# A change to a kernel

A Trainium2 kernel in raw Bass. Each change is traced through the code before it is run; then its result is given, and at the end why.

## The inputs

From the reference program:

~~~python
kernel_name = 'mk_seq_preln_d1_jaxref_r8_61f6dc'
_drawn_inputs = setup_inputs
def setup_inputs(seed: int=0):
    np.random.seed(seed)
    _w = jnp.asarray
    def _L0_attn_setup():
        import jax, jax.numpy as jnp
        import numpy as np
        N_HEADS = 16
        HEAD_DIM = 64
        ROPE_THETA = 10000.0
        EPS = 1e-06
        def _rmsnorm(x, w):
            rms = jnp.sqrt(jnp.mean(jnp.square(x), axis=-1, keepdims=True) + EPS)
            return x / rms * w
        def _rope(x, cos, sin):
            x1, x2 = jnp.split(x, 2, axis=-1)
            return jnp.concatenate([x1 * cos - x2 * sin, x1 * sin + x2 * cos], axis=-1)
        key = jax.random.key(seed)
        ks = jax.random.split(key, 3)
        B, T, C = (2, 256, 128)
        x = jax.random.normal(ks[0], (B, T, C), dtype=jnp.float32)
        wqkv = jax.random.normal(ks[1], (3 * N_HEADS * HEAD_DIM, C), dtype=jnp.float32) * C ** (-0.5)
        wo = jax.random.normal(ks[2], (C, N_HEADS * HEAD_DIM), dtype=jnp.float32) * (N_HEADS * HEAD_DIM) ** (-0.5)
        q_norm_w = jnp.ones((HEAD_DIM,), dtype=jnp.float32)
        k_norm_w = jnp.ones((HEAD_DIM,), dtype=jnp.float32)
        return {'x': x, 'wqkv': wqkv, 'wo': wo, 'q_norm_w': q_norm_w, 'k_norm_w': k_norm_w}
    _L0_attn_in = _L0_attn_setup()
    def _L0_ffn_setup():
        import math
        import jax, jax.numpy as jnp
        import numpy as np
        NUM_EXPERTS = 16
        TOP_K = 2
        CAPACITY_FACTOR = 1.25
        key = jax.random.key(seed)
        k1, k2, k3, k4 = jax.random.split(key, 4)
        d, dff, E = (128, 512, NUM_EXPERTS)
        x = jax.random.normal(k1, (4, 256, d), dtype=jnp.float32)
        router_w = jax.random.normal(k2, (E, d), dtype=jnp.float32) * d ** (-0.5)
        router_b = jnp.zeros((E,), dtype=jnp.float32)
        w1 = jax.random.normal(k3, (E, d, dff), dtype=jnp.float32) * 0.02
        b1 = jnp.zeros((E, dff), dtype=jnp.float32)
        w2 = jax.random.normal(k4, (E, dff, d), dtype=jnp.float32) * 0.02
        b2 = jnp.zeros((E, d), dtype=jnp.float32)
        return {'x': x, 'router_w': router_w, 'router_b': router_b, 'w1': w1, 'b1': b1, 'w2': w2, 'b2': b2}
    _L0_ffn_in = _L0_ffn_setup()
    _d = {'L0_attn_x': _L0_attn_in['x'], 'L0_attn_wqkv': _L0_attn_in['wqkv'], 'L0_attn_wo': _L0_attn_in['wo'], 'L0_attn_q_norm_w': _L0_attn_in['q_norm_w'], 'L0_attn_k_norm_w': _L0_attn_in['k_norm_w'], 'L0_ffn_router_w': _L0_ffn_in['router_w'], 'L0_ffn_router_b': _L0_ffn_in['router_b'], 'L0_ffn_w1': _L0_ffn_in['w1'], 'L0_ffn_b1': _L0_ffn_in['b1'], 'L0_ffn_w2': _L0_ffn_in['w2'], 'L0_ffn_b2': _L0_ffn_in['b2']}
    _x0 = _d['L0_attn_x']
    _d['L0_attn_x'] = jax.random.normal(jax.random.fold_in(jax.random.key(seed), 1), (8, 512, 128), dtype=_x0.dtype)
    del _x0
    return _d
def setup_inputs(seed=0):
    import zlib
    import numpy as np
    out = dict(_drawn_inputs(seed))
    spreads = {'L0_attn_q_norm_w': (1.0, 0.2),
     'L0_attn_k_norm_w': (1.0, 0.2),
     'L0_ffn_router_b': (0.0, 0.294),
     'L0_ffn_b1': (0.0, 0.455),
     'L0_ffn_b2': (0.0, 0.1)}
    factors = {}
    for name, (base, spread) in spreads.items():
        noise = np.random.default_rng([zlib.crc32(name.encode()), seed]).standard_normal(out[name].shape)
        drawn = base * np.exp(spread * noise) if base else spread * noise
        out[name] = jnp.asarray(drawn.astype(out[name].dtype))
    for name, factor in factors.items():
        out[name] = (out[name] * factor).astype(out[name].dtype)
    return out
~~~

## The kernel

This version passes the check below. Parts that the changes do not touch are left out, as marked.

~~~python
import concourse.bass as bass
from concourse import mybir
from contextlib import ExitStack
F32 = mybir.dt.float32
BF16 = mybir.dt.bfloat16
U32 = mybir.dt.uint32
ALU = mybir.AluOpType
ACT = mybir.ActivationFunctionType
AX = mybir.AxisListType
P = 128
B, T, C = 8, 512, 128
H, D = 16, 64
TPB = T // P
NT = B * TPB
NP = H // 2
UNITS = B * NP
QKV = 3 * P
E, F, TOPK = 16, 512, 2
FC = F // P
CAP = -(-5 * B * T * TOPK // (4 * E))
SJ = CAP // P
HALF = CAP // 2
SLOTS = E * CAP
RMS_EPS, LN_EPS = 1e-6, 1e-5
MASKED = -1e30
LOADS = 4
LAG = 2
PROB_OFF = [P * q * (q + 1) // 2 for q in range(TPB)]
PROB_COLS = P * TPB * (TPB + 1) // 2
PLAIN, PROJECT_OUT, ROUTE = "plain", "project_out", "route"
class Step:
    def __init__(self, number, parity, pair_before, batch, extra=PLAIN):
        self.number, self.parity, self.pair_before = number, parity, pair_before
        self.batch, self.extra = batch, extra
def attention_steps(eng):
    for s in range(-2, 3):
        yield Step(s, s % 2, (s - 1) % NP, 0)
    with eng.Fori(0, B - 1) as b:
        with eng.Fori(0, NP // 2 - 1) as it:
            for k in range(2):
                yield Step(b * 8 + it * 2 + (3 + k), (1 + k) % 2, it * 2 + (2 + k), b)
        yield Step(b * 8 + 9, 1, 0, b, PROJECT_OUT)
        yield Step(b * 8 + 10, 0, 1, b, ROUTE)
    for s in range(UNITS - 5, UNITS + 1):
        yield Step(s, s % 2, (s - 1) % NP, B - 1)
def has_unit(step, offset):
    return not isinstance(step.number, int) or 0 <= step.number + offset < UNITS
def has_tile(step, q, lag):
    return not isinstance(step.number, int) or 0 <= 4 * step.number + q - lag < 4 * UNITS
def tiles_of(t, batch):
    if isinstance(batch, int):
        return t[:, batch * TPB:(batch + 1) * TPB]
    return t[:, bass.ds(batch * TPB, TPB)]
def settle(eng, s_mark):
    eng.sem_inc(s_mark, 1)
def wait(eng, sem, value):
    if isinstance(value, int) and value <= 0:
        return
    eng.wait_ge(sem, value)
def build(nc, x_in, wqkv_in, wo_in, qw_in, kw_in, rw_in, rb_in, w1_in, b1_in, w2_in, b2_in, cos_in, sin_in, out):
    packed = nc.dram_tensor("packed", (SLOTS, C), F32, kind="Internal").ap()
    expert_out = nc.dram_tensor("expert_out", (SLOTS, C), F32, kind="Internal").ap()
# ... lines 63 to 65 left out
    with ExitStack() as ctx:
        def sb(name, shape, dt=F32):
            return ctx.enter_context(nc.sbuf_tensor(name, shape, dt))
        def psum(name, shape, dt=F32):
            return inner.enter_context(nc.psum_tensor(name, shape, dt))
        def sem(name):
            return ctx.enter_context(nc.semaphore(name))
        inner = ctx.enter_context(ExitStack())
        def sba(name, shape, dt=F32):
            return inner.enter_context(nc.sbuf_tensor(name, shape, dt))
# ... lines 76 to 78 left out
        logits = sb("logits", [P, NT, E])
        ident = sb("ident", [P, P])
        identb = sb("identb", [P, P], BF16)
        before = sb("before", [P, P], BF16)
# ... lines 83 to 95 left out
        cost = sba("cost", [P, TPB, D])
        sint = sba("sint", [P, TPB, D])
        wbuf = sba("wbuf", [P, 2, QKV])
        xbuf = sba("xbuf", [P, 2, T])
        raw = sba("raw", [P, 2, TPB, QKV])
        vbuf = sba("vbuf", [P, 2, TPB, P])
        sq = sba("sq", [P, TPB, 2 * P])
        ss = sba("ss", [P, TPB * 4])
        ssv = sba("ssv", [P, TPB * 4])
        rstd = sba("rstd", [P, TPB * 4])
        sc = sba("sc", [P, TPB, 2 * P])
        rot = sba("rot", [P, TPB, 2 * P])
        swp = sba("swp", [P, TPB, 2 * P])
        qkT = sba("qkT", [P, 2, 2, T])
        negm = sba("negm", [P, TPB, 2])
        psums = sba("psums", [P, TPB, 2])
        rinv = sba("rinv", [P, TPB, 2])
        prob = sba("prob", [P, 2, PROB_COLS])
        probT = sba("probT", [P, 2, TPB, T])
        outT = sba("outT", [P, NP, T])
        yT = sba("yT", [P, T])
        rw = sba("rw", [P, E])
        rb = sba("rb", [P, E])
        eps = sba("eps", [P, 2])
        xn2T = sba("xn2T", [P, TPB, P])
        bank_s = psum("bank_s", [P, 2, 2, 512])
        bank_t = psum("bank_t", [P, 2, 512])
        bank_o = psum("bank_o", [P, 512])
        bank_m = psum("bank_m", [P, 512])
        s_load = sem("s_load")
        s_tables = sem("s_tables")
        s_x = sem("s_x")
        s_const = sem("s_const")
        s_mark = sem("s_mark")
        s_tab = sem("s_tab")
        s_bn = sem("s_bn")
# ... lines 132 to 139 left out
        s_raw = sem("s_raw")
        s_probA = sem("s_probA")
        s_xn2 = sem("s_xn2")
        s_xn2T = sem("s_xn2T")
        s_router = sem("s_router")
        s_logits = sem("s_logits")
        s_v = [sem("s_v0"), sem("s_v1")]
        s_sq = sem("s_sq")
        s_ss = sem("s_ss")
        s_ssv = sem("s_ssv")
        s_rstd = sem("s_rstd")
        s_sc = sem("s_sc")
        s_cos = sem("s_cos")
        s_sin = sem("s_sin")
        s_rope = sem("s_rope")
        s_qkTp = sem("s_qkTp")
        s_qkT = sem("s_qkT")
        s_scores = sem("s_scores")
        s_negm = sem("s_negm")
        s_exp = sem("s_exp")
        s_rinv = sem("s_rinv")
        s_norm = sem("s_norm")
        s_pt = sem("s_pt")
        s_probT = sem("s_probT")
        s_pv = sem("s_pv")
        s_outT = sem("s_outT")
        s_y = sem("s_y")
        s_yT = sem("s_yT")
        s_yt = sem("s_yt")
        s_x2 = sem("s_x2")
        s_zero = sem("s_zero")
        s_fill = sem("s_fill")
        def qk_heads(t):
            return t[:, :, :].rearrange("p t (a d) -> p t a d", d=D)
        def by_head(t):
            return t[:, :, :].rearrange("p t (a h d) -> p (t a) h d", a=2, h=2)
        def table(t):
            return t[:, :, :, :].rearrange("p t a d -> p (t a) d")
        def prob_tile(h, q):
            return prob[:, h, PROB_OFF[q]:PROB_OFF[q] + (q + 1) * P]
        with nc.Block() as block:
            @block.sync
            def _(sp):
                sp.dma_start(x[:, 0:TPB, :], x_tiles[:, 0, :, :]).then_inc(s_x, 16)
                for dst, src in ((cost[:, :, :], cos_in), (sint[:, :, :], sin_in),
                                 (normw[:, 0, :], qw_in.rearrange("(a d) -> a d", a=1).to_broadcast([P, D])),
                                 (normw[:, 1, :], kw_in.rearrange("(a d) -> a d", a=1).to_broadcast([P, D]))):
                    sp.dma_start(dst, src).then_inc(s_tables, 16)
                for dst, src in ((wqkv[:, :, :], wqkv_in), (wo[:, :, :], wo_in), (rw[:, :], rw_in),
                                 (rb[:, :], rb_in.rearrange("(a n) -> a n", a=1).to_broadcast([P, E]))):
                    sp.dma_start(dst, src).then_inc(s_load, 16)
                with sp.Fori(1, B) as b:
                    sp.wait_ge(s_x, b * 16)
                    settle(sp, s_mark)
                    sp.dma_start(x[:, bass.ds(b * TPB, TPB), :],
                                 x_tiles[:, bass.ds(b, 1), :, :].rearrange("p b t c -> p (b t) c")).then_inc(s_x, 16)
                sp.wait_ge(s_zero, 1)
                for r in range(SLOTS // zero_rows):
# ... lines 198 to 201 left out
                def operands(b, p):
                    sp.wait_ge(s_xnT, b + 1)
                    sp.dma_start(wbuf[:, p % 2, :], wqkv[:, p, :]).then_inc(s_w[p % 2], 16)
                    xn = xnT_all[:, bass.ds(b * TPB, TPB), :] if not isinstance(b, int) else \
                        xnT_all[:, b * TPB:(b + 1) * TPB, :]
                    sp.dma_start(xbuf[:, p % 2, :], xn.rearrange("p t k -> p (t k)")).then_inc(s_w[p % 2], 16)
                def values(u, p):
                    wait(sp, s_raw, u * 4 + 4)
                    wait(sp, s_pv, u)
                    sp.dma_start(vbuf[:, p % 2, :, :], raw[:, p % 2, :, 2 * P:QKV]).then_inc(s_v[p % 2], 16)
                operands(0, 0)
# ... lines 213 to 216 left out
                with sp.Fori(0, B - 1) as b:
                    for p in range(1, NP + 1):
                        values(b * NP + p, p)
                        sp.wait_ge(s_proj, b * (4 * NP) + (4 * p + 4))
                        settle(sp, s_mark)
                        operands(b if p + 2 < NP else b + 1, (p + 2) % NP)
                for p in range(1, NP):
                    values((B - 1) * NP + p, p)
# ... lines 225 to 228 left out
            def _(pool):
                g = nc.gpsimd
                g.memset(ident[:, :], 0.0)
                g.memset(identb[:, :], 0.0)
                g.memset(causal[:, :], 0.0)
# ... lines 234 to 238 left out
                pool.wait_ge(s_const, 1)
                for m in (ident, identb):
                    g.affine_select(out=m[:, :], in_=m[:, :], compare_op=ALU.not_equal, fill=1.0, base=0,
                                    pattern=[[-1, P]], channel_multiplier=1)
# ... lines 243 to 247 left out
                def ln_rstd(count, par):
                    pool.wait_ge(s_mv, count + 1)
                    g.tensor_tensor(out=lnv[:, par, :], in0=mv[:, par, :, 1], in1=eps[:, 1:2].to_broadcast([P, TPB]),
                                    op=ALU.add).then_inc(s_lnv, 1)
                    pool.wait_ge(s_lnv, count + 1)
                    g.tensor_tensor(out=lnr[:, par, :], in0=lnv[:, par, :], in1=half[:, 0:1].to_broadcast([P, TPB]),
                                    op=ALU.pow).then_inc(s_lnr, 1)
# ... lines 255 to 260 left out
                for step in attention_steps(pool):
                    n = step.number
                    if has_unit(step, 1):
                        wait(pool, s_sin, n + 2)
                        wait(pool, s_cos, n + 2)
                        g.tensor_tensor(out=rot[:, :, :], in0=rot[:, :, :], in1=swp[:, :, :], op=ALU.add).then_inc(s_rope, 1)
                    if step.extra == ROUTE:
                        ln_rstd(step.batch + B, 0)
                    if has_unit(step, 2):
                        wait(pool, s_ss, n + 3)
                        g.tensor_tensor(out=ssv[:, :], in0=ss[:, :], in1=eps[:, 0:1].to_broadcast([P, 16]),
                                        op=ALU.add).then_inc(s_ssv, 1)
                        wait(pool, s_ssv, n + 3)
                        g.tensor_tensor(out=rstd[:, :], in0=ssv[:, :], in1=half[:, 0:1].to_broadcast([P, 16]),
                                        op=ALU.pow).then_inc(s_rstd, 1)
                        wait(pool, s_sc, n + 3)
                        src, dst, tab = by_head(sc), by_head(swp), table(sinw)
                        for lo, hi in ((0, D // 2), (D // 2, 0)):
                            last = g.tensor_tensor(
                                out=dst[:, :, :, lo:lo + D // 2], in0=src[:, :, :, hi:hi + D // 2],
                                in1=tab[:, :, None, lo:lo + D // 2].to_broadcast([P, 8, 2, D // 2]), op=ALU.mult)
                        last.then_inc(s_sin, 1)
                ln_rstd(2 * B - 1, 0)
            @block.vector
            def _(dve):
# ... lines 286 to 288 left out
                def ln_stats(count, b, par):
                    for i in range(TPB):
                        last = v.bn_stats(stats[:, par, i, :], row(b, i))
                    last.then_inc(s_bn, 1)
                    dve.wait_ge(s_bn, count + 1)
                    settle(dve, s_mark)
                    for i in range(TPB):
                        last = v.bn_aggr(mv[:, par, i, :], stats[:, par, i, :])
                    last.then_inc(s_mv, 1)
                def ln_apply(count, b, par):
                    dve.wait_ge(s_lnr, count + 1)
                    for i in range(TPB):
                        last = v.tensor_scalar(lnx[:, par, i, :], row(b, i), mv[:, par, i, 0:1], lnr[:, par, i:i + 1],
                                               ALU.subtract, ALU.mult)
                    last.then_inc(s_lnx, 1)
                def row(b, i):
                    if isinstance(b, int):
                        return x[:, b * TPB + i, :]
                    return x[:, bass.ds(b * TPB + i, 1), :].rearrange("p a c -> p (a c)")
                for par in range(2):
                    dve.wait_ge(s_x, 16 * par + 16)
# ... lines 310 to 312 left out
                for a in range(2):
                    scale = D ** -0.5 if a == 0 else 1.0
                    v.scalar_tensor_tensor(out=cosw[:, :, a, :], in0=cost[:, :, :], scalar=scale,
                                           in1=normw[:, a, None, :].to_broadcast([P, TPB, D]), op0=ALU.mult, op1=ALU.mult)
                    for lo, hi in ((0, D // 2), (D // 2, 0)):
                        last = v.scalar_tensor_tensor(
                            out=sinw[:, :, a, lo:lo + D // 2], in0=sint[:, :, lo:lo + D // 2], scalar=scale,
                            in1=normw[:, a, None, hi:hi + D // 2].to_broadcast([P, TPB, D // 2]), op0=ALU.mult, op1=ALU.mult)
                last.then_inc(s_tab, 1)
                dve.wait_ge(s_tab, 1)
                with dve.Fori(1, B // 2) as k:
                    for par in range(2):
                        b = k * 2 + par
                        dve.wait_ge(s_x, b * 16 + 16)
                        settle(dve, s_mark)
                        ln_stats(b, b, par)
                        dve.wait_ge(s_lnT, b - 1)
                        ln_apply(b, b, par)
                def project_out(b):
                    dve.wait_ge(s_yt, b + 1)
                    v.tensor_tensor(out=tiles_of(x, b), in0=tiles_of(x, b),
                                    in1=bank_m[:, :].rearrange("p (t c) -> p t c", c=C), op=ALU.add).then_inc(s_x2, 1)
                def add_router_bias(b):
                    dve.wait_ge(s_router, b + 1)
                    v.tensor_tensor(out=tiles_of(logits, b), in0=bank_m[:, 0:TPB * E].rearrange("p (t e) -> p t e", e=E),
                                    in1=rb[:, None, :].to_broadcast([P, TPB, E]), op=ALU.add).then_inc(s_logits, 1)
                for step in attention_steps(dve):
                    n, b = step.number, step.batch
                    for q in range(4):
                        if has_tile(step, q, 1):
                            r = (q - 1) % 4
                            wait(dve, s_exp, n * 4 + q)
                            v.reciprocal(rinv[:, r, :], psums[:, r, :]).then_inc(s_rinv, 1)
                            wait(dve, s_rinv, n * 4 + q)
                            for h in range(2):
                                last = v.tensor_scalar(prob_tile(h, r), prob_tile(h, r), rinv[:, r, h:h + 1], None,
                                                       ALU.mult)
                            last.then_inc(s_norm, 1)
                        if has_unit(step, 0):
                            wait(dve, s_scores, n * 4 + (q + 1))
                            v.tensor_reduce(out=negm[:, q, :], in_=bank_s[:, q % 2, :, 0:(q + 1) * P], axis=AX.X,
                                            op=ALU.max, negate=True).then_inc(s_negm, 1)
                        if q == 0 and has_unit(step, 1):
                            wait(dve, s_sc, n + 2)
                            wait(dve, s_qkTp, n * 2 + 2)
                            v.tensor_tensor(out=by_head(rot), in0=by_head(sc),
                                            in1=table(cosw)[:, :, None, :].to_broadcast([P, 8, 2, D]),
                                            op=ALU.mult).then_inc(s_cos, 1)
                        if q == 2 and has_unit(step, 2):
                            wait(dve, s_sq, n + 3)
                            v.tensor_reduce(out=ss[:, :], in_=qk_heads(sq), axis=AX.X, op=ALU.add).then_inc(s_ss, 1)
                        if (q - LAG) % 4 != 3 and has_tile(step, q, LAG):
                            r = (q - LAG) % 4
                            wait(dve, s_pt, n * 4 + (q - LAG + 1))
                            v.tensor_copy(
                                probT[:, :, 0:r + 1, r * P:(r + 1) * P],
                                bank_t[:, :, 0:(r + 1) * P].rearrange("p h (j k) -> p h j k", k=P)).then_inc(s_probT, 1)
                        if q == 3 and has_unit(step, 2):
                            wait(dve, s_rstd, n + 3)
                            wait(dve, s_sin, n + 2)
                            v.tensor_tensor(
                                out=qk_heads(sc), in0=raw[:, step.parity, :, 0:2 * P].rearrange("p t (a d) -> p t a d", d=D),
                                in1=rstd[:, :].rearrange("p (t a) -> p t a", a=4)[:, :, :, None].to_broadcast([P, TPB, 4, D]),
                                op=ALU.mult).then_inc(s_sc, 1)
                        if step.extra == PROJECT_OUT and q == 3:
                            project_out(b)
                        if step.extra == ROUTE:
                            if q == 0:
                                dve.wait_ge(s_x2, b + 2)
                                settle(dve, s_mark)
                                ln_stats(b + B, b, 0)
                            if q == 1:
                                ln_apply(b + B, b, 0)
# ... lines 386 to 393 left out
            def _(act):
                a = nc.scalar
                def normed_out(bb, par):
                    act.wait_ge(s_lnT, bb + 1)
                    if not isinstance(bb, int):
                        settle(act, s_mark)
                    a.activation(tiles_of(xnT_all, bb), bank_t[:, par, :].rearrange("p (t k) -> p t k", k=P),
                                 ACT.Copy).then_inc(s_xnT, 1)
                for par in range(2):
                    normed_out(par, par)
                with act.Fori(1, B // 2) as k:
                    for par in range(2):
                        normed_out(k * 2 + par, par)
                def attention_projected(b):
                    act.wait_ge(s_y, b + 1)
                    a.activation(yT[:, :], bank_o[:, :], ACT.Copy).then_inc(s_yT, 1)
                def normed_x2(b):
                    act.wait_ge(s_lnT, b + (B + 1))
                    a.activation(xn2T[:, :, :], bank_m[:, :].rearrange("p (t k) -> p t k", k=P), ACT.Copy).then_inc(s_xn2T, 1)
                    a.activation(tiles_of(xn2, b), lnx[:, 0, :, :], ACT.Copy).then_inc(s_xn2, 1)
                for step in attention_steps(act):
                    n, par, b = step.number, step.parity, step.batch
                    up = (par + 1) % 2
                    def exp_tile(q):
                        if has_unit(step, 0):
                            wait(act, s_negm, n * 4 + (q + 1))
                            for h in range(2):
                                last = a.activation(prob_tile(h, q), bank_s[:, q % 2, h, 0:(q + 1) * P], ACT.Exp,
                                                    bias=negm[:, q, h:h + 1], accum_out=psums[:, q, h:h + 1])
                            last.then_inc(s_exp, 1)
                    def projected(i):
                        if has_unit(step, 2):
                            if i == 0:
                                wait(act, s_v[par], n * 8 + (16 - 8 * par))
                                wait(act, s_sc, n + 1)
                            wait(act, s_proj, n * 4 + (i + 9))
                            a.activation(raw[:, par, i, :], bank_m[:, 0:QKV], ACT.Copy).then_inc(s_raw, 1)
                    def qk_out(w):
                        if has_unit(step, 1):
                            wait(act, s_qkTp, n * 2 + (3 + w))
                            a.activation(qkT[:, up, w, :], bank_m[:, :], ACT.Copy).then_inc(s_qkT, 1)
                    projected(0)
                    exp_tile(0)
                    projected(1)
                    projected(2)
                    exp_tile(1)
                    if has_tile(step, 1, LAG):
                        wait(act, s_pt, n * 4)
                        a.activation(probT[:, :, :, 3 * P:T], bank_t[:, :, :].rearrange("p h (j k) -> p h j k", k=P),
                                     ACT.Copy).then_inc(s_probA, 1)
                    projected(3)
                    if step.extra == PROJECT_OUT:
                        attention_projected(b)
                    if has_unit(step, 2):
                        wait(act, s_ss, n + 2)
                        wait(act, s_raw, n * 4 + 12)
                        a.activation(sq[:, :, :], raw[:, par, :, 0:2 * P], ACT.Square, scale=D ** -0.5).then_inc(s_sq, 1)
                    exp_tile(2)
                    if step.extra == ROUTE:
                        normed_x2(b)
                    if has_unit(step, -1):
                        wait(act, s_pv, n + 1)
                        settle(act, s_mark)
                        p = step.pair_before
                        dst = outT[:, p, :] if isinstance(p, int) else \
                            outT[:, bass.ds(p, 1), :].rearrange("p a k -> p (a k)")
                        a.activation(dst, bank_o[:, :], ACT.Copy).then_inc(s_outT, 1)
                    qk_out(0)
                    qk_out(1)
                    exp_tile(3)
                attention_projected(B - 1)
                normed_x2(B - 1)
            @block.tensor
            def _(pe):
                t = nc.tensor
                pe.sem_inc(s_pv, 1)
                pe.wait_ge(s_const, 2)
                def normed(bb, par):
                    pe.wait_ge(s_lnx, bb + 1)
                    if not isinstance(bb, int):
                        pe.wait_ge(s_xnT, bb - 1)
                    for i in range(TPB):
                        last = t.transpose(bank_t[:, par, i * P:(i + 1) * P], lnx[:, par, i, :], ident[:, :])
                    last.then_inc(s_lnT, 1)
                for par in range(2):
# ... lines 479 to 484 left out
                def project_out(pairs):
                    for p in pairs:
                        last = t.matmul(bank_o[:, :], wo[:, p, :], outT[:, p, :], start=(p == 0), stop=(p == NP - 1),
                                        skip_group_check=True)
                    return last
                def projected_back(b, kt):
                    pe.wait_ge(s_qkT, kt)
                    pe.wait_ge(s_yT, b + 1)
                    for i in range(TPB):
                        last = t.transpose(bank_m[:, i * P:(i + 1) * P], yT[:, i * P:(i + 1) * P], ident[:, :])
                    last.then_inc(s_yt, 1)
                def normed_x2(b):
                    pe.wait_ge(s_lnx, b + (B + 1))
                    for i in range(TPB):
                        last = t.transpose(bank_m[:, i * P:(i + 1) * P], lnx[:, 0, i, :], ident[:, :])
                    last.then_inc(s_lnT, 1)
                def router(b):
                    pe.wait_ge(s_xn2T, b + 1)
                    for i in range(TPB):
                        last = t.matmul(bank_m[:, i * E:(i + 1) * E], xn2T[:, i, :], rw[:, :], start=True, stop=True)
                    last.then_inc(s_router, 1)
                for step in attention_steps(pe):
                    n, par, b = step.number, step.parity, step.batch
                    up = (par + 1) % 2
                    def scores(q):
                        if not has_unit(step, 0):
                            return
                        if q == 0:
                            wait(pe, s_qkT, n * 2 + 2)
                        wait(pe, s_exp, n * 4 + (q - 1))
                        keys = (q + 1) * P
                        for h in range(2):
                            t.matmul(bank_s[:, q % 2, h, 0:keys], qkT[D * h:D * h + D, par, 0, q * P:keys],
                                     qkT[D * h:D * h + D, par, 1, 0:keys], start=True, stop=False, skip_group_check=True)
                        for h in range(2):
                            last = t.matmul(bank_s[:, q % 2, h, q * P:keys], identb[:, :], causal[:, :],
                                            start=False, stop=True, skip_group_check=True)
                        last.then_inc(s_scores, 1)
                    def project(i):
                        if not has_unit(step, 2):
                            return
                        if i == 0:
                            wait(pe, s_w[par], n * 16 + (64 - 16 * par))
                            if step.extra == ROUTE:
                                wait(pe, s_x2, b + 2)
                            else:
                                wait(pe, s_logits, b + 1)
                                wait(pe, s_qkT, n * 2 + 2)
                                if isinstance(n, int) and n < 0:
                                    wait(pe, s_raw, 4 * (n + 2))
                        else:
                            wait(pe, s_raw, n * 4 + (8 + i))
                        t.matmul(bank_m[:, 0:QKV], xbuf[:, par, i * P:(i + 1) * P], wbuf[:, par, :],
                                 start=True, stop=True).then_inc(s_proj, 1)
                    def transposed(q):
                        if not has_tile(step, q, LAG):
                            return
                        r = (q - LAG) % 4
                        u = n + (q - LAG - r) // 4
                        wait(pe, s_norm, n * 4 + (q - LAG + 1))
                        if r == 0:
                            wait(pe, s_probA, u)
                        else:
                            wait(pe, s_probT, u * 3 + r)
                        for h in range(2):
                            for j in range(r + 1):
                                last = t.transpose(bank_t[:, h, j * P:(j + 1) * P],
                                                   prob[:, h, PROB_OFF[r] + j * P:PROB_OFF[r] + (j + 1) * P], ident[:, :])
                        last.then_inc(s_pt, 1)
                    def values():
                        if not has_unit(step, -1):
                            return
                        wait(pe, s_probT, n * 3)
                        wait(pe, s_probA, n)
                        wait(pe, s_v[up], n * 8 + (8 - 8 * up))
                        if step.extra == PROJECT_OUT:
                            wait(pe, s_yT, b + 1)
                        for j in range(TPB):
                            for h in range(2):
                                last = t.matmul(bank_o[D * h:D * h + D, j * P:T], vbuf[:, up, j, D * h:D * h + D],
                                                probT[:, h, j, j * P:T], start=(j == 0), stop=(j == TPB - 1),
                                                skip_group_check=True)
                        last.then_inc(s_pv, 1)
                    def qk_transposed(w):
                        if not has_unit(step, 1):
                            return
                        if w:
                            wait(pe, s_qkT, n * 2 + 3)
                        else:
                            wait(pe, s_rope, n + 2)
                            if step.extra == ROUTE:
                                wait(pe, s_xn2T, b + 1)
                            elif has_unit(step, 2):
                                wait(pe, s_raw, n * 4 + 12)
                            else:
                                wait(pe, s_qkT, n * 2 + 2)
                        for i in range(TPB):
                            last = t.transpose(bank_m[:, i * P:(i + 1) * P], rot[:, i, w * P:(w + 1) * P], ident[:, :])
                        last.then_inc(s_qkTp, 1)
                    scores(0)
                    project(0)
                    transposed(0)
                    if step.extra == PROJECT_OUT:
                        pe.wait_ge(s_outT, b * 8 + 8)
                        project_out(range(NP // 2))
                    project(1)
                    scores(1)
                    project(2)
                    transposed(1)
                    if step.extra == PROJECT_OUT:
                        project_out(range(NP // 2, NP)).then_inc(s_y, 1)
                    project(3)
                    scores(2)
                    if step.extra == ROUTE:
                        wait(pe, s_raw, n * 4 + 12)
                        normed_x2(b)
                    values()
                    transposed(2)
                    qk_transposed(0)
                    scores(3)
                    qk_transposed(1)
                    transposed(3)
                    if step.extra == PROJECT_OUT:
                        projected_back(b, n * 2 + 4)
                    if step.extra == ROUTE:
                        pe.wait_ge(s_qkT, n * 2 + 4)
                        router(b)
                pe.wait_ge(s_outT, UNITS)
                project_out(range(NP)).then_inc(s_y, 1)
                projected_back(B - 1, 2 * UNITS)
                pe.wait_ge(s_x2, B + 1)
                normed_x2(B - 1)
                router(B - 1)
        inner.close()
        experts(nc, x, xn2, logits, ident, before, onesb, s_mark, s_fill, 16 * (SLOTS // zero_rows), out_tiles,
                packed, expert_out, w1_in, b1_in, w2_in, b2_in)
def experts(nc, x, xn2, logits, ident, before, onesb, s_mark, s_fill, fill_count, out_tiles, packed, expert_out,
# ... lines 622 to 625 left out
    with ExitStack() as ctx:
        def sb(name, shape, dt=F32):
            return ctx.enter_context(nc.sbuf_tensor(name, shape, dt))
        def psum(name, shape, dt=F32):
            return ctx.enter_context(nc.psum_tensor(name, shape, dt))
        def sem(name):
            return ctx.enter_context(nc.semaphore(name))
# ... lines 633 to 689 left out
        with nc.Block() as block:
            @block.sync
            def _(sp):
                for dst, src in ((b1[:, :], b1_in),
                                 (b2[:, :, :].rearrange("p e c -> p (e c)"),
                                  b2_in.rearrange("(a e) c -> a (e c)", a=1).to_broadcast([P, E * C]))):
                    sp.dma_start(dst, src).then_inc(s_load, 16)
                def load_slots(e, par):
                    src = packed_view[:, e] if isinstance(e, int) else \
                        packed_view[:, bass.ds(e, 1)].rearrange("p e j c -> p (e j) c")
                    sp.dma_start(xe[:, par, :, :], src).then_inc(s_xe[par], 16)
                def load_w1(e, par):
                    src = w1_in[e] if isinstance(e, int) else w1_in[bass.ds(e, 1)].rearrange("e p f -> p (e f)")
                    sp.dma_start(w1[:, par, :], src).then_inc(s_w1[par], 16)
                def load_w2(e, par):
                    src = w2_view[:, e] if isinstance(e, int) else \
                        w2_view[:, bass.ds(e, 1)].rearrange("p e c n -> p (e c) n")
                    sp.dma_start(w2[:, par, :, :], src).then_inc(s_w2[par], 16)
                def store_expert(e, par):
                    sp.wait_ge(s_ye, e * 2 + 3)
                    settle(sp, s_mark)
                    dst = expert_view[:, e] if isinstance(e, int) else \
                        expert_view[:, bass.ds(e, 1)].rearrange("p e j c -> p (e j) c")
                    sp.dma_start(dst, ye[:, par, :, :]).then_inc(s_store[par], 16)
                for e in range(2):
                    load_w1(e, e)
# ... lines 716 to 764 left out
            def _(dve):
# ... lines 766 to 768 left out
                def then(ins):
                    steps[0] += 1
                    ins.then_inc(s_r, 1)
                    dve.wait_ge(s_r, steps[0])
                dve.wait_ge(s_load, 32)
                dve.wait_ge(s_iota, 1)
                def over_experts(t):
                    return t[:, :, None].to_broadcast([P, NT, E])
# ... lines 777 to 821 left out
                def add_bias(e, par):
                    bias = b2[:, e, :] if isinstance(e, int) else b2[:, bass.ds(e, 1), :].rearrange("p a c -> p (a c)")
                    wait(dve, s_store[par], e * 8 - 8 * par)
                    for part, (lo, n) in enumerate(((0, 4), (4, 1))):
                        dve.wait_ge(s_yp, e * 2 + (part + 1))
                        v.tensor_tensor(out=ye[:, par, lo:lo + n, :],
                                        in0=bank_y[:, part, 0:n * C].rearrange("p (j c) -> p j c", c=C),
                                        in1=bias[:, None, :].to_broadcast([P, n, C]), op=ALU.add).then_inc(s_ye, 1)
                def slots_out(e, par):
                    dve.wait_ge(s_xTp, e + 1)
                    v.tensor_copy(xeT[:, par, 0:512], bank_x[:, 0, :])
                    v.tensor_copy(xeT[:, par, 512:CAP], bank_x[:, 1, 0:CAP - 512]).then_inc(s_xT, 1)
# ... lines 834 to 847 left out
                    def column(t, i):
                        n = k * (2 * TPB) + (par * TPB + i)
                        return t[:, n:n + 1] if isinstance(n, int) else t[:, bass.ds(n, 1)]
# ... lines 851 to 866 left out
            @block.scalar
            def _(act):
                a = nc.scalar
                act.wait_ge(s_gap, 1)
                a.activation(egap[:, :], gap[:, :], ACT.Exp).then_inc(s_egap, 1)
                act.wait_ge(s_load, 32)
                with act.Fori(0, E // 2) as k:
                    for par in range(2):
                        e = k * 2 + par
                        for c in range(FC):
                            for hf in range(2):
                                act.wait_ge(s_hp, e * 8 + (2 * c + hf + 1))
                                settle(act, s_mark)
                                a.activation(hT[:, par, c, hf * HALF:(hf + 1) * HALF], bank_h[:, c % 2, hf, 0:HALF],
                                             ACT.Gelu, bias=b1[:, bass.ds(e * FC + c, 1)]).then_inc(s_h, 1)
            @block.tensor
            def _(pe):
# ... lines 884 to 889 left out
                def slots_in(e, par):
                    pe.wait_ge(s_xe[par], e * 8 + (16 - 8 * par))
                    wait(pe, s_xT, e)
                    for j in range(SJ):
                        last = t.transpose(bank_x[:, j // 4, (j % 4) * P:(j % 4 + 1) * P], xe[:, par, j, :], ident[:, :])
                    last.then_inc(s_xTp, 1)
                def hidden(e, par):
                    pe.wait_ge(s_xT, e + 1)
                    pe.wait_ge(s_w1[par], e * 8 + (16 - 8 * par))
                    for c in range(FC):
                        for hf in range(2):
                            wait(pe, s_h, e * 8 + (2 * c + hf - 3))
                            t.matmul(bank_h[:, c % 2, hf, 0:HALF], w1[:, par, c * P:(c + 1) * P],
                                     xeT[:, par, hf * HALF:(hf + 1) * HALF], start=True, stop=True).then_inc(s_hp, 1)
                def outputs(e, par):
                    pe.wait_ge(s_h, e * 8 + 8)
                    pe.wait_ge(s_w2[par], e * 8 + (16 - 8 * par))
                    wait(pe, s_ye, e * 2 + 1)
                    for j in range(SJ):
                        for c in range(FC):
                            last = t.matmul(bank_y[:, j // 4, (j % 4) * C:(j % 4 + 1) * C], hT[:, par, c, j * P:(j + 1) * P],
                                            w2[:, par, c, :], start=(c == 0), stop=(c == FC - 1))
                        if j >= 3:
                            last.then_inc(s_yp, 1)
# ... lines 914 to 924 left out
def rope_tables():
    import numpy as np
    inv_freq = np.float32(1.0) / np.float32(10000.0) ** (np.arange(0, D, 2, dtype=np.float32) / np.float32(D))
    angle = np.arange(T, dtype=np.float32)[:, None] * inv_freq
    cos, sin = np.cos(angle), np.sin(angle)
    def tiles(a):
        return np.ascontiguousarray(a.reshape(TPB, P, D).transpose(1, 0, 2)).astype(np.float32)
    return tiles(np.concatenate([cos, cos], axis=1)), tiles(np.concatenate([-sin, sin], axis=1))
def kernel(L0_attn_x, L0_attn_wqkv, L0_attn_wo, L0_attn_q_norm_w, L0_attn_k_norm_w, L0_ffn_router_w,
# ... lines 934 to 954 left out
    args = [nc.dram_tensor(f"in_{n}", a.shape, mybir.dt.from_np(a.dtype), kind="ExternalInput").ap() for n, a in laid.items()]
    out = nc.dram_tensor("out_0", (B, T, C), F32, kind="ExternalOutput").ap()
# ... lines 957 to 960 left out
~~~

## The check

Each version is built for the chip and then run in the instruction-level simulator with its race detector on. The run must end, and the outputs must be finite and agree with the reference within bounds. A version can fail by a data race, a semaphore race, a deadlock, NaN or inf, wrong values, a read of memory that it has not written, or a refusal by the build. The simulator fills memory that was never written with NaN and refuses most reads of bytes that still belong to an earlier tile.

## Change 1, to the kernel above

~~~diff
--- before.py
+++ after.py
@@ -108,10 +108,11 @@
         swp = sba("swp", [P, TPB, 2 * P])
         qkT = sba("qkT", [P, 2, 2, T])
         negm = sba("negm", [P, TPB, 2])
-        psums = sba("psums", [P, TPB, 2])
-        rinv = sba("rinv", [P, TPB, 2])
+        psums = sba("psums", [P, 2, TPB, 2])
+        rinv = sba("rinv", [P, TPB, 2, D])
         prob = sba("prob", [P, 2, PROB_COLS])
         probT = sba("probT", [P, 2, TPB, T])
+        invT = sba("invT", [P, T])
         outT = sba("outT", [P, NP, T])
         yT = sba("yT", [P, T])
         rw = sba("rw", [P, E])
@@ -158,7 +159,8 @@
         s_negm = sem("s_negm")
         s_exp = sem("s_exp")
         s_rinv = sem("s_rinv")
-        s_norm = sem("s_norm")
+        s_inv = sem("s_inv")
+        s_invT = sem("s_invT")
         s_pt = sem("s_pt")
         s_probT = sem("s_probT")
         s_pv = sem("s_pv")
@@ -339,19 +341,15 @@
                 for step in attention_steps(dve):
                     n, b = step.number, step.batch
                     for q in range(4):
-                        if has_tile(step, q, 1):
-                            r = (q - 1) % 4
-                            wait(dve, s_exp, n * 4 + q)
-                            v.reciprocal(rinv[:, r, :], psums[:, r, :]).then_inc(s_rinv, 1)
-                            wait(dve, s_rinv, n * 4 + q)
-                            for h in range(2):
-                                last = v.tensor_scalar(prob_tile(h, r), prob_tile(h, r), rinv[:, r, h:h + 1], None,
-                                                       ALU.mult)
-                            last.then_inc(s_norm, 1)
                         if has_unit(step, 0):
                             wait(dve, s_scores, n * 4 + (q + 1))
                             v.tensor_reduce(out=negm[:, q, :], in_=bank_s[:, q % 2, :, 0:(q + 1) * P], axis=AX.X,
                                             op=ALU.max, negate=True).then_inc(s_negm, 1)
+                        if q == 1 and has_unit(step, -1):
+                            wait(dve, s_exp, n * 4)
+                            v.reciprocal(rinv[:, :, :, :].rearrange("p t h d -> p (t h) d"),
+                                         psums[:, 1 - step.parity, :, :].rearrange("p t h -> p (t h)")[:, :, None]
+                                         .to_broadcast([P, 2 * TPB, D])).then_inc(s_rinv, 1)
                         if q == 0 and has_unit(step, 1):
                             wait(dve, s_sc, n + 2)
                             wait(dve, s_qkTp, n * 2 + 2)
@@ -361,12 +359,19 @@
                         if q == 2 and has_unit(step, 2):
                             wait(dve, s_sq, n + 3)
                             v.tensor_reduce(out=ss[:, :], in_=qk_heads(sq), axis=AX.X, op=ALU.add).then_inc(s_ss, 1)
-                        if (q - LAG) % 4 != 3 and has_tile(step, q, LAG):
+                        if (q - LAG) % 4 in (1, 2) and has_tile(step, q, LAG):
                             r = (q - LAG) % 4
                             wait(dve, s_pt, n * 4 + (q - LAG + 1))
                             v.tensor_copy(
                                 probT[:, :, 0:r + 1, r * P:(r + 1) * P],
                                 bank_t[:, :, 0:(r + 1) * P].rearrange("p h (j k) -> p h j k", k=P)).then_inc(s_probT, 1)
+                        if q == 2 and has_unit(step, -1):
+                            wait(dve, s_invT, n)
+                            wait(dve, s_pv, n + 1)
+                            p = step.pair_before
+                            dst = outT[:, p, :] if isinstance(p, int) else \
+                                outT[:, bass.ds(p, 1), :].rearrange("p a k -> p (a k)")
+                            v.tensor_tensor(out=dst, in0=bank_o[:, :], in1=invT[:, :], op=ALU.mult).then_inc(s_outT, 1)
                         if q == 3 and has_unit(step, 2):
                             wait(dve, s_rstd, n + 3)
                             wait(dve, s_sin, n + 2)
@@ -419,7 +424,7 @@
                             wait(act, s_negm, n * 4 + (q + 1))
                             for h in range(2):
                                 last = a.activation(prob_tile(h, q), bank_s[:, q % 2, h, 0:(q + 1) * P], ACT.Exp,
-                                                    bias=negm[:, q, h:h + 1], accum_out=psums[:, q, h:h + 1])
+                                                    bias=negm[:, q, h:h + 1], accum_out=psums[:, par, q, h:h + 1])
                             last.then_inc(s_exp, 1)
                     def projected(i):
                         if has_unit(step, 2):
@@ -451,13 +456,15 @@
                     exp_tile(2)
                     if step.extra == ROUTE:
                         normed_x2(b)
+                    if has_tile(step, 2, LAG):
+                        wait(act, s_pt, n * 4 + 1)
+                        if has_unit(step, -1):
+                            wait(act, s_inv, n)
+                        a.activation(probT[:, :, 0, 0:P], bank_t[:, :, 0:P], ACT.Copy).then_inc(s_probA, 1)
                     if has_unit(step, -1):
-                        wait(act, s_pv, n + 1)
-                        settle(act, s_mark)
-                        p = step.pair_before
-                        dst = outT[:, p, :] if isinstance(p, int) else \
-                            outT[:, bass.ds(p, 1), :].rearrange("p a k -> p (a k)")
-                        a.activation(dst, bank_o[:, :], ACT.Copy).then_inc(s_outT, 1)
+                        wait(act, s_inv, n)
+                        a.activation(invT[:, :].rearrange("p (a k) -> p a k", a=2), bank_t[:, :, P:3 * P],
+                                     ACT.Copy).then_inc(s_invT, 1)
                     qk_out(0)
                     qk_out(1)
                     exp_tile(3)
@@ -541,11 +548,16 @@
                             return
                         r = (q - LAG) % 4
                         u = n + (q - LAG - r) // 4
-                        wait(pe, s_norm, n * 4 + (q - LAG + 1))
+                        if not has_unit(step, 0):
+                            wait(pe, s_exp, n * 4 + (q - LAG + 1))
                         if r == 0:
-                            wait(pe, s_probA, u)
+                            wait(pe, s_probA, u * 2)
+                        elif r > 1:
+                            wait(pe, s_probT, u * 2 + (r - 1))
+                        elif has_unit(step, -1):
+                            wait(pe, s_invT, n)
                         else:
-                            wait(pe, s_probT, u * 3 + r)
+                            wait(pe, s_probA, u * 2 + 1)
                         for h in range(2):
                             for j in range(r + 1):
                                 last = t.transpose(bank_t[:, h, j * P:(j + 1) * P],
@@ -554,8 +566,9 @@
                     def values():
                         if not has_unit(step, -1):
                             return
-                        wait(pe, s_probT, n * 3)
-                        wait(pe, s_probA, n)
+                        wait(pe, s_rinv, n)
+                        wait(pe, s_probA, n * 2)
+                        wait(pe, s_probT, n * 2)
                         wait(pe, s_v[up], n * 8 + (8 - 8 * up))
                         if step.extra == PROJECT_OUT:
                             wait(pe, s_yT, b + 1)
@@ -565,6 +578,13 @@
                                                 probT[:, h, j, j * P:T], start=(j == 0), stop=(j == TPB - 1),
                                                 skip_group_check=True)
                         last.then_inc(s_pv, 1)
+                    def inverse_sums():
+                        if not has_unit(step, -1):
+                            return
+                        for i in range(TPB):
+                            last = t.transpose(bank_t[:, i // 2, (i % 2 + 1) * P:(i % 2 + 2) * P],
+                                               rinv[:, i, :, :].rearrange("p h d -> p (h d)"), ident[:, :])
+                        last.then_inc(s_inv, 1)
                     def qk_transposed(w):
                         if not has_unit(step, 1):
                             return
@@ -600,6 +620,7 @@
                         normed_x2(b)
                     values()
                     transposed(2)
+                    inverse_sums()
                     qk_transposed(0)
                     scores(3)
                     qk_transposed(1)
~~~

### Trace

1. The diff, in order.
- `psums` becomes `[P, 2, TPB, 2]`, `rinv` becomes `[P, TPB, 2, D]`, and `invT [P, T]` is new.
- `s_norm` goes; `s_inv` and `s_invT` come.
- DVE: the per-tile reciprocal and scaling of `prob` go. One broadcast reciprocal is added at q==1.
- DVE: the `probT` copy is kept for r = 1, 2 only. A multiply `bank_o * invT -> outT` is added at q==2.
- ACT: `accum_out` takes a parity index. The r=0 `probT` copy moves here (`s_probA`), an `invT` copy is added, and the `outT` copy goes.
- PE: waits in `transposed` and `values` are recounted. `inverse_sums` writes `bank_t` columns P:3P in both halves.

2. Is the layout right? `rinv[:, i, :, :]` is [query, h*64+d], so its transpose has row 64h+d and column query. `bank_o[D*h:D*h+D, ...]` has the same rows. Tiles i=0,1 go to half 0 at 128 and 256, and tiles i=2,3 to half 1 at the same columns. `invT` viewed with a=2 reads `bank_t[:, :, P:3 * P]`, giving columns 0, 128, 256, 384. Dividing after the value product is the same arithmetic. The row maximum is subtracted, so each sum is near 1 or more and finite.

3. `psums` parity. Unit n is written at `par`; step n reads `1 - step.parity`, which is unit n-1. The loop steps 8b+3+2it+k have parity (1+k)%2, and 8b+9 and 8b+10 have 1 and 0, all true parities. The read follows `wait(dve, s_exp, n * 4)`, which is all four tiles of unit n-1. Its next overwrite is exp of unit n+1, which waits `s_negm` 4n+5, issued on DVE after the reciprocal. VectorE is strict FIFO by the Trainium skill's ScalarE/VectorE queue statement in "PSUM — Partial Sum Buffer". Closed.

4. Is `prob` complete before each transpose, now that `s_norm` is gone? Tile 0 needs exp 4n+1, and `scores(2)` waits 4n+1 first. Tile 1 needs 4n+2, and `scores(3)` waits that. Tile 2 of unit n-1 needs 4n-1 (`scores(0)`). Tile 3 needs 4n (`scores(1)`). At n=64 there are no scores, and `if not has_unit(step, 0)` supplies 255 and 256. In reverse, exp(q) overwrites tile q only after `s_negm` from `scores(q)`. PE issues that after the old tile's transpose, and matmuls complete in program order.

5. Counts of `s_probA`. ACT increments for r=0 of unit u (2u+1), then for r=3 of unit u at step u+1 (2u+2).
- n=0: `transposed(2)` waits 0, skipped; `transposed(3)` takes the else branch and waits 1, which r=0 gives.
- n=1: `transposed(2)` waits 2, the r=3 copy of unit 0, and `values` waits 2.
- n=64: `values` waits 128, the last r=3 copy; `has_tile(step, 1, LAG)` is 255 < 256, so it exists.

6. Counts of `s_probT`: r=1 gives 2u+1, r=2 gives 2u+2. `transposed(0)` (r=2, u=n-1) waits 2n-1 and `transposed(1)` waits 2n. `values` waits 2n. `s_pt` is unchanged: 4n-1, 4n, 4n+1, 4n+2 through a step, matching the ACT waits `n * 4` and `n * 4 + 1`.

7. Can a reader of `bank_t` collide with `inverse_sums`? The r=0 copy reads columns 0:P of both banks while PE next writes P:3P of those same banks. The skill's PSUM page makes a same-bank write and read an error even at disjoint columns. ACT waits `s_pt` and then `if has_unit(step, -1): wait(act, s_inv, n)` before that copy, so both sets of transposes are done. PE's next write, `transposed(3)`, waits `s_invT` n, and the `invT` copy follows the r=0 copy on ACT. The earlier readers r=2 and r=3 are covered by `values`' waits on 2n and 2n. At n=64 the same waits stand. Closed on every step.

8. `rinv`. DVE writes at step n, q==1, so `s_rinv` reaches n. `values` waits n before `inverse_sums`. The next write at n+1 follows the `s_scores` wait for q=1 of step n+1, issued by PE after `inverse_sums`. Closed.

9. `invT`. DVE waits `s_invT` n. The ACT overwrite at n+1 waits `s_inv` n+1, which follows `s_rinv` n+1, which DVE issues after its multiply of step n. Closed.

10. It waits `s_probT` 2n+2, the DVE r=2 copy at step n+1, q==0, after the step n multiply. `project_out` waits `s_outT` 8b+8, reached at step 8b+8; the tail waits 64. At step 8b+9 the multiply overwrites pair 0 only after `s_pv` n+1, and `values` follows both halves of `project_out` and the `s_yT` wait. `s_pv` starts at 1, so step n gives n+1.

11. `probT` overwrites. The r=0 copy waits 4n+1 and the r=1 copy 4n+2, both after `values` of step n. The r=2 and r=3 copies of step n+1 follow as well. Closed.

12. Is there a cycle? In step n DVE issues negm 2 before the new q==2 waits, so ACT passes `exp_tile(2)`. `s_sq` precedes it on ACT and needs `s_proj` from `project(3)`. That needs exp 4n and the q==0 copy, both earlier. PE reaches `values` needing `s_rinv` n (q==1) and then `inverse_sums`. ACT makes the copies and DVE continues. On ROUTE, ACT's `normed_x2` needs `s_lnx` from DVE's q==1, ahead of the q==2 wait, with PE's `normed_x2` ahead of `values`. On PROJECT_OUT, `values` waits `s_yT`, and ACT makes it after `projected(3)`, before any new wait. DVE's `project_out` sits at q==3. No cycle.

13. Do other buffers rest on removed waits? `negm[:, q]` overwrite at step n follows `scores(q)`, which waited exp 4n+q-1, above the needed 4n+q-3. `bank_s` waits are unchanged. `bank_m` waits name `s_raw`, `s_qkT`, `s_logits`, `s_x2`, `s_xn2T` directly.

14. Legality. The multiply has one PSUM input and one SBUF input; all partitions start at 0. The reciprocal has shape [P, 8, 64] on both sides. Transposes are fp32 with `ident`, 128 columns each, inside one bank. The multiply's register destination has no `settle`, but `project_out(b)` on DVE also writes a register-addressed output by `tensor_tensor` after a wait; that shows the form exists, while register pressure on DVE cannot be counted from the text. Space grows by 32 + 2016 + 2048 = 4096 bytes. Named buffers plus visible uses of the partly omitted ones come to roughly 176 KiB, against about 208 KiB usable. The omitted declarations leave the exact total open, but it is far from the limit.

15. Each changed count closes at the first, middle and last step. The riskiest new access is ACT's r=0 read of `bank_t` beside `inverse_sums`' writes in the same banks; `wait(act, s_inv, n)` before it and `wait(pe, s_invT, n)` after it close it. The remaining doubt is the builder's handling of the dynamic `outT` slice on DVE. The forecast is a pass.

Verdict before the run: it passes the check (chance of passing: 89 in 100).

### Result

The version passed the check.

## Why change 1 passed

A near version was refused by the build:

~~~text
AssertionError: matmul: the stationary operand (lhsT) lowers to [[8, 128], [1, 2], [0, 64]], which must be a [K, M] pattern with exactly one free dimension (got 3 dims including the partition dim); slice or rearrange lhsT so its free dims merge (the compiler back end: "RHS AP can only have one free dimension")
  line 969, in kernel: build(nc, *args, out)
  line 466, in build: @block.tensor
  line 612, in _: inverse_sums()
  line 576, in inverse_sums: last = t.transpose(bank_t[:, i // 2, (i % 2 + 1) * P:(i % 2 + 2) * P],
~~~

From that version to this one (the hunks that bear on the fault; 5 others are left out):

~~~diff
--- before.py
+++ after.py
@@ -110,5 +110,5 @@
         negm = sba("negm", [P, TPB, 2])
         psums = sba("psums", [P, 2, TPB, 2])
-        rinv = sba("rinv", [P, TPB, 2])
+        rinv = sba("rinv", [P, TPB, 2, D])
         prob = sba("prob", [P, 2, PROB_COLS])
         probT = sba("probT", [P, 2, TPB, T])
@@ -348,5 +348,7 @@
                         if q == 1 and has_unit(step, -1):
                             wait(dve, s_exp, n * 4)
-                            v.reciprocal(rinv[:, :, :], psums[:, 1 - step.parity, :, :]).then_inc(s_rinv, 1)
+                            v.reciprocal(rinv[:, :, :, :].rearrange("p t h d -> p (t h) d"),
+                                         psums[:, 1 - step.parity, :, :].rearrange("p t h -> p (t h)")[:, :, None]
+                                         .to_broadcast([P, 2 * TPB, D])).then_inc(s_rinv, 1)
                         if q == 0 and has_unit(step, 1):
                             wait(dve, s_sc, n + 2)
@@ -571,9 +582,7 @@
                         if not has_unit(step, -1):
                             return
-                        wait(pe, s_rinv, n)
-                        wait(pe, s_probA, n)
                         for i in range(TPB):
                             last = t.transpose(bank_t[:, i // 2, (i % 2 + 1) * P:(i % 2 + 2) * P],
-                                               rinv[:, i, :, None].to_broadcast([P, 2, D]), ident[:, :])
+                                               rinv[:, i, :, :].rearrange("p h d -> p (h d)"), ident[:, :])
                         last.then_inc(s_inv, 1)
                     def qk_transposed(w):
~~~

The rule comes from the message: the stationary operand of `t.transpose` must be a [K, M] pattern with exactly one free dimension. It is not stated for this builder in the Trainium skill.

`inverse_sums` needs 64 equal rows per head, so each reciprocal must appear 64 times along the 128 stationary columns. The near version asked for this by broadcast: `rinv[:, i, :, None].to_broadcast([P, 2, D])`. With `rinv` at 4 * 2 = 8 elements per partition, that lowers to `[[8, 128], [1, 2], [0, 64]]`. A step of 0 inside a step of 1 cannot merge into one dimension, so the build stopped at that call.

The passing version stores the repetition. `rinv` is `[P, TPB, 2, D]`, and the DVE reciprocal applies the broadcast to its input, `psums[...]`, writing all 8 * 64 = 512 values. Then `rinv[:, i, :, :].rearrange("p h d -> p (h d)")` is 128 contiguous elements, since the h step is 64 and d has 64 steps of 1. That is one free dimension. The near version's remaining behaviour after this refusal is not run.

On a chip. No chip run of this version is shown, and a pass in the simulator leaves that open.

The trace in hindsight. The forecast was right. Steps 3 to 12 carry the ordering. Step 14 reached the operand only as "128 columns each, inside one bank" and never tested for a single free dimension, the rule the near version broke.

Step 8 is false for the last trip: "follows the `s_scores` wait for q=1 of step n+1". At step 64 `has_unit(step, 0)` is false and that wait is absent. There `wait(dve, s_exp, n * 4)`, 256, does the job: tile 3's exp follows `scores(3)`, issued after `inverse_sums` of step 63.

Step 14's "roughly 176 KiB" rests on left-out declarations. The result settles fit, and the builder's acceptance of the dynamic `outT` slice on DVE.

To carry over. When a broadcast view becomes the stationary operand of a transpose or matmul, write out its steps and check that the free dimensions merge into one; a step of 0 inside a step of 1 does not.
